# A change to a kernel

A Trainium2 kernel in raw Bass. Each change is traced through the code before it is run; then its result is given, and at the end why.

## The inputs

From the reference program:

~~~python
kernel_name = 'mk_adaln_ffn_d2_seqx_r8_3f1e5d'
~~~

The reference program's inputs, by name, type and shape:

~~~text
x: float32 [64, 32, 512]
itok_B_78_3631: int32 [64]
itok_B_2_6: int32 [64]
L0_cond_log_dt: float32 [32]
L0_cond_C: float32 [32, 64, 2]
L0_cond_log_A_real: float32 [32, 64]
L0_cond_A_imag: float32 [32, 64]
L0_cond_D: float32 [32]
L0_ffn_w1: float32 [1792, 512]
L0_ffn_w1_scale: float32 [14, 4]
L0_ffn_w3: float32 [1792, 512]
L0_ffn_w3_scale: float32 [14, 4]
L0_ffn_w2: float32 [512, 1792]
L0_ffn_w2_scale: float32 [4, 14]
L1_cond_W_gate: float32 [1376, 512]
L1_cond_W_up: float32 [1376, 512]
L1_cond_W_down: float32 [512, 1376]
L1_cond_A_gate: float32 [1, 16, 16, 512]
L1_cond_B_gate: float32 [1, 16, 1376, 16]
L1_cond_A_up: float32 [1, 16, 16, 512]
L1_cond_B_up: float32 [1, 16, 1376, 16]
L1_cond_A_down: float32 [1, 16, 16, 1376]
L1_cond_B_down: float32 [1, 16, 512, 16]
L1_ffn_W: float32 [512, 512]
L1_ffn_b: float32 [512]
~~~

## The kernel

This version passes the check below. Parts that the changes do not touch are left out, as marked.

~~~python
from contextlib import ExitStack
import numpy as np
import concourse.bass as bass
from concourse import mybir
F32 = mybir.dt.float32
F32R = mybir.dt.float32r
BF16 = mybir.dt.bfloat16
I32 = mybir.dt.int32
ALU = mybir.AluOpType
ACT = mybir.ActivationFunctionType
AX = mybir.AxisListType
P = 128
BATCH, HEADS, L = 64, 32, 512
TOK = BATCH * HEADS
KB = L // P
NT = 4
TT = TOK // NT
HPT = HEADS // NT
BPT = BATCH // NT
F0, F1 = 1792, 1376
NF0 = F0 // P
NF1 = -(-F1 // P)
NC0 = NF0 // 2
NC1 = -(-NF1 // 2)
EXP, RANK = 16, 16
GB = P // RANK
NG = BATCH // GB
NSUB = TOK // P
GT = GB * HEADS
NSTATE = 64
NA, NB = 16, 32
KROW = L + P
YD = 3
MAGIC = float(3 << 22)
LN2_HI, LN2_LO = 0.693359375, -2.12194440e-4
LOG2E = 1.4426950408889634
TWO_PI = 6.283185
EPS = 1e-5
def bc(ap, dim, n):
    ap = ap.unsqueeze(dim)
    shape = list(ap.shape)
    shape[dim] = n
    return ap.to_broadcast(shape)
def build(nc, x_t, par, d_row, length, idx, w0, sc0, w1, tab_a, tab_l, tab_bd, wq, bias, rowbase, out):
    with ExitStack() as top:
        scope = [top]
        def sb(name, shape, dt=F32):
            return scope[0].enter_context(nc.sbuf_tensor(name, shape, dt))
        def sem(name):
            return top.enter_context(nc.semaphore(name))
        krev = nc.dram_tensor("krev", (HEADS, KROW), F32, kind="Internal").ap()
        ps_gu = [top.enter_context(nc.psum_tensor(f"ps_gu{i}", [P, 512], F32))[:] for i in range(3)]
        ps_d = top.enter_context(nc.psum_tensor("ps_d", [P, 4, 512], F32))
        ps_t = top.enter_context(nc.psum_tensor("ps_t", [P, 512], F32))
        G_BANK, U_BANK = (0, 2), (1, 0)
        acc = sb("acc", [P, KB, TOK])
        a_hi = sb("a_hi", [P, KB, TOK], F32R)
# ... lines 58 to 62 left out
            dn_f = sb("dn_f", [P, 4, L])
# ... lines 64 to 66 left out
        raw = sb("raw", [P, 2, 3, L])
# ... lines 68 to 71 left out
        ident_f = sb("ident_f", [P, P])
# ... lines 73 to 84 left out
        def by_head(t):
            return t[:].rearrange("p k (b h) -> p k b h", h=HEADS)
        def past(eng, s, n):
            if not (isinstance(n, int) and n == 0):
                eng.wait_ge(s, n)
        def mm3(pe, out_ap, st_hi, st_lo, mv_hi, mv_lo, start, stop, skip=False):
            pe.matmul(out_ap, st_hi, mv_hi, start=start, stop=False, skip_group_check=skip)
            pe.matmul(out_ap, st_hi, mv_lo, start=False, stop=False, skip_group_check=skip)
            return pe.matmul(out_ap, st_lo, mv_hi, start=False, stop=stop, skip_group_check=skip)
# ... lines 94 to 106 left out
        s_ev, s_evk, s_x1h, s_x1l = sem("s_ev"), sem("s_evk"), sem("s_x1h"), sem("s_x1l")
# ... lines 108 to 115 left out
        e_b, e_cc, e_qm, e_wp, e_wm, e_wq, e_ss, e_am, e_rt, e_cl, e_qb, e_tp, e_qt = (sem(n) for n in (
            "e_b", "e_cc", "e_qm", "e_wp", "e_wm", "e_wq", "e_ss", "e_am", "e_rt", "e_cl", "e_qb", "e_tp", "e_qt"))
        e_w = [sem(f"e_w{i}") for i in range(2)]
        e_zf, e_xs, e_xt, e_y, e_yb, e_gb, e_op, e_od, e_out = (sem(n) for n in (
            "e_zf", "e_xs", "e_xt", "e_y", "e_yb", "e_gb", "e_op", "e_od", "e_out"))
        ss, am, ra, cc, dq = (sb(n, [P, NSUB]) for n in ("ss", "am", "ra", "cc", "dq"))
        with ExitStack() as layer0:
# ... lines 123 to 148 left out
            S = sb("S", [P, HEADS, NA])
# ... lines 150 to 173 left out
        zf = z_new[:, :, 0:2 * TT]
        qb = z_new[:].bitcast(BF16)[:, :, 4 * TT:6 * TT]
# ... lines 176 to 183 left out
        ad_lo = sb("ad_lo", [P, 2, 2 * P], F32R)
        b_lo = sb("b_lo", [P, 2, 2, 2 * P], F32R)
        with ExitStack() as last_stage:
            scope[0] = last_stage
            gb = sb("gb", [P, YD, L])
        scope[0] = top
        td = sb("td", [P, TOK])
        CL = NC0 + NC1 - 1
        M1, ML = NC0 * NT, CL * NT
        RL = ML - M1
        tdm = s_act[:, 1]
        bd_raw = raw[:, 1, 0:2]
        bd_hi = gu_hi[:, 1].rearrange("p a k n -> p a (k n)")
        bd_lo = gu_lo[:, 1].rearrange("p a k n -> p a (k n)")
        bias_sb = raw[:, 1, 2]
        x_sum = [dn_f[:, 1], dn_f[:, 3]]
        w_q = raw[:, 0, 0:2].rearrange("p a n -> p (a n)").bitcast(BF16).rearrange("p (k n) -> p k n", n=L)
        w_blk = [raw[:, i, 2] for i in range(2)]
        ps_y = [ps_gu[1], ps_gu[0]]
        q_bank = [ps_gu[2].bitcast(BF16), ps_t[:].bitcast(BF16)]
        o_rows = out.rearrange("b h n -> (b h) n")
        def x_tile(a, t, k):
            return a[:, k, :, t * HPT:(t + 1) * HPT]
        def lanes(t):
            return t[:, 0:2].rearrange("p a n -> p (a n)")
        def b_rows(f):
            return lr_raw[:, :, f * 2 * P:(f + 1) * 2 * P]
        def gather(pool, dst, table, group):
            return pool.indirect_dma_start(out=dst, out_offset=None, in_=table,
                                           in_offset=bass.IndirectOffsetOnAxis(ap=group, axis=0))
        with nc.Block() as block:
            @block.sync
            def _(sp):
# ... lines 217 to 221 left out
                for f in range(2):
                    sp.dma_start(raw[:, f].rearrange("p a n -> p (a n)"), w0[f]).then_inc(s_raw0[f], 16)
                sp.dma_start(acc[:], x_t).then_inc(s_x, 16)
                sp.dma_start(rowb[:], rowbase).then_inc(s_rb, 16)
# ... lines 226 to 241 left out
                def weights(c):
                    for f in range(2):
                        sp.wait_ge(s_wlg[f], c)
                        sp.wait_ge(s_wld[f], c)
                        sp.dma_start(raw[:, f].rearrange("p a n -> p (a n)"),
                                     w0[bass.ds(c * 2 + f, 1)].rearrange("a p n -> p (a n)")).then_inc(s_raw0[f], 16)
# ... lines 248 to 256 left out
                for f in range(2):
                    sp.wait_ge(s_wlg[f], NC0)
                    sp.wait_ge(s_wld[f], NC0)
                    sp.dma_start(raw[:, f].rearrange("p a n -> p (a n)"), w1[f]).then_inc(s_raw0[f], 16)
                with sp.Fori(NC0, CL) as c:
                    for f in range(2):
# ... lines 263 to 269 left out
                for k in range(KB):
                    if k >= 2:
                        sp.wait_ge(e_wq, k - 1)
                    sp.dma_start(w_blk[k % 2], wq[:, k]).then_inc(e_w[k % 2], 16)
                sp.wait_ge(e_wq, KB)
                sp.dma_start(bias_sb, bass.AP(tensor=bias.tensor, offset=0, ap=[[0, P], [1, L]])).then_inc(e_b, 16)
                for s in range(NSUB):
                    if s % 4 == 3:
# ... lines 278 to 283 left out
            def _(pool):
# ... lines 285 to 298 left out
                def link(ins):
                    pool_chain[0] += 1
                    ins.then_inc(s_plink, 1)
                    pool.wait_ge(s_plink, pool_chain[0])
                def ts(o, i, a, b, op0, op1=None):
                    link(pool.tensor_scalar(o, i, a, b, op0, op1) if op1 is not None
                         else pool.tensor_scalar(o, i, a, 0.0, op0, ALU.add))
                def tt(o, i, j, op):
                    link(pool.tensor_tensor(o, i, j, op))
                def stt(o, i, s, j, op0, op1):
                    ts(t2, i, s, None, op0)
                    tt(o, t2, j, op1)
                def poly_expm1(p, r):
                    ts(p, r, 1.0 / 5040, None, ALU.mult)
                    for c in (1.0 / 720, 1.0 / 120, 1.0 / 24, 1.0 / 6, 0.5, 1.0):
                        stt(p, p, c, r, ALU.add, ALU.mult)
# ... lines 315 to 363 left out
                pool.affine_select(out=lm, in_=lm, compare_op=ALU.is_ge, fill=0.0, base=RANK - 1,
                                   pattern=[[RANK, GB], [0, HEADS]], channel_multiplier=-1).then_inc(s_grid, 1)
                pool.memset(ident_f[:], 0.0).then_inc(s_id, 1)
                pool.wait_ge(s_id, 1)
                pool.affine_select(out=ident_f[:], in_=ident_f[:], compare_op=ALU.not_equal, fill=1.0, base=0,
# ... lines 369 to 386 left out
                def step(t):
                    for g in range(2):
                        gather(pool, lr_raw[:, g], tab_l, rows[:, 2 * t + g:2 * t + g + 1]).then_inc(r_l, 16)
                def lora_down_rows(t):
                    for g in range(2):
                        gather(pool, bd_raw[:, g], tab_bd, rows0[:, 2 * t + g:2 * t + g + 1]).then_inc(r_bd, 16)
# ... lines 393 to 403 left out
                        pool.sem_inc(r_turn, 1)
                        step(t)
                    pool.wait_ge(r_l, c * (32 * NT) + 32 * (NT - M1))
                    pool.sem_inc(r_turn, 1)
                    pool.tensor_scalar(rows[:], rows[:], float(EXP * RANK), 0.0, ALU.add, ALU.add).then_inc(r_next, 1)
                    pool.wait_ge(r_next, c + (1 - NC0))
                    pool.wait_ge(r_bl, c * NT + (NT - M1))
                    pool.wait_ge(r_lt, c * NT + (NT - M1))
                    pool.sem_inc(r_turn, 1)
                    step(0)
                pool.wait_ge(s_wlg[1], CL + 1)
                pool.wait_ge(s_wld[1], CL + 1)
                lora_down_rows(0)
                def x_sums(first, end):
                    for s in range(first, end):
                        if s >= 2:
                            pool.wait_ge(e_xt, s - 1)
                        sl = slice(s * P, (s + 1) * P)
                        pool.tensor_tensor(x_sum[s % 2].rearrange("p (k n) -> p k n", k=KB), a_hi[:, :, sl].bitcast(F32),
                                           a_lo[:, :, sl].bitcast(F32), ALU.add).then_inc(e_xs, 1)
                for t in range(1, NT):
                    pool.wait_ge(r_bl, RL + t)
                    pool.wait_ge(r_lt, RL + t)
                    step(t)
                    if t == 2:
                        pool.wait_ge(s_d[1], ML)
                    if t >= 2:
                        x_sums(4 * t - 8, 4 * t - 4)
                    pool.wait_ge(r_bdl, t)
                    lora_down_rows(t)
                x_sums(8, NSUB)
                for s in range(NSUB):
                    if s % 4 == 3:
                        continue
                    pool.wait_ge(e_gb, s + 1)
                    pool.wait_ge(s_ev, ML + s // 4 + 1)
                    pool.tensor_tensor(z[:, s], z[:, s], gb[:, s % YD], ALU.add).then_inc(e_op, 1)
            @block.tensor
            def _(pe):
                pe.wait_ge(s_sf, 4)
                pe.wait_ge(s_grid, 2)
                for t in range(NT):
                    pe.matmul(pk[:, t], onehot[:], dm[:, t * HPT:(t + 1) * HPT, :], start=True, stop=True)
                    for h in range(HPT):
                        last = pe.matmul(pk[:, t, h, :], S[:, t * HPT + h, :], Fm[:, t * HPT + h, :], start=False, stop=True,
                                         skip_group_check=True)
                    last.then_inc(s_kp, 1)
                pe.wait_ge(s_x, 16)
                pe.wait_ge(s_id, 2)
                def conv(t):
                    if t:
                        pe.wait_ge(s_T, 16 * (t + 1))
                    for q in range(4):
# ... lines 457 to 464 left out
                        for i in range(2):
                            hh = 2 * q + i
                            for d in range(KB):
                                last = pe.matmul(bank[:, i, d:KB, :], toep[:, hh, L - P * (d + 1):L - P * d],
                                                 acc4[:, 0:KB - d, :, t * HPT + hh], start=(d == 0), stop=True,
                                                 skip_group_check=True)
                        last.then_inc(s_conv, 1)
                def chunk(c, first, last_chunk):
                    for t in range(NT):
# ... lines 474 to 476 left out
                        for f in range(2):
# ... lines 478 to 481 left out
                            for k in range(KB):
                                mv = (a_hi4[:, k, :, t * HPT:(t + 1) * HPT], a_lo4[:, k, :, t * HPT:(t + 1) * HPT])
                                last = mm3(pe, ps_gu[G_BANK[f]], gu_hi[:, f, 0, k], gu_lo[:, f, 0, k], *mv,
                                           start=(k == 0), stop=(k == KB - 1))
                            last.then_inc(s_g[f], 1)
                            if f:
                                pe.wait_ge(s_silu[0], m + 1)
                            elif not (first and t == 0):
                                pe.wait_ge(s_mul[0], m)
                            for k in range(KB):
                                mv = (a_hi4[:, k, :, t * HPT:(t + 1) * HPT], a_lo4[:, k, :, t * HPT:(t + 1) * HPT])
                                last = mm3(pe, ps_gu[U_BANK[f]], gu_hi[:, f, 1, k], gu_lo[:, f, 1, k], *mv,
                                           start=(k == 0), stop=(k == KB - 1))
                            last.then_inc(s_u[f], 1)
                        if first and t + 1 < NT:
                            conv(t + 1)
# ... lines 498 to 512 left out
                def transposes(u, n):
                    pe.wait_ge(c_a[u], n * 16 + 16)
                    past(pe, c_al[u], n)
                    for j in range(2 * KB):
                        last = pe.transpose(a_bank[u][:, j * P:(j + 1) * P], ar_raw[:, u, j * P:(j + 1) * P], ident_f[:])
                    last.then_inc(c_tr[u], 1)
                def pair(i, last_pair):
                    for u in range(2):
# ... lines 521 to 528 left out
                        for w in range(2):
                            for k in range(KB):
                                if first and u == 0 and w == 0:
                                    pe.wait_ge(s_x1l, KB * (NT - 1) + k + 1)
                                last = mm3(pe, t_bank[u][:, w], ar_hi[:, u, w * KB + k], ar_lo[:, u, w * KB + k],
                                           a_hi[:, k, at], a_lo[:, k, at], start=(k == 0), stop=(k == KB - 1), skip=True)
                        last.then_inc(c_tp[u], 1)
                pe.wait_ge(s_ev, M1)
                transposes(0, 0)
                pair(0, False)
# ... lines 539 to 541 left out
                def gate_up(bank, w, f, slot, t, b_ready):
                    at = slice(t * TT, (t + 1) * TT)
                    for k in range(KB):
                        mm3(pe, bank, gu_hi[:, f, w, k], gu_lo[:, f, w, k], a_hi[:, k, at], a_lo[:, k, at],
                            start=(k == 0), stop=(k == KB - 1))
                    pe.wait_ge(r_bl, b_ready)
                    for g in range(2):
                        at = slice((2 * t + g) * GT, (2 * t + g + 1) * GT)
                        wn = slice(w * P, (w + 1) * P)
                        last = mm3(pe, bank[:, g * GT:(g + 1) * GT], b_hi[:, slot, g, wn], b_lo[:, slot, g, wn],
                                   t_hi[:, w, at], t_lo[:, w, at], start=False, stop=True, skip=True)
                    return last
                def transposes(bank, nf, r):
                    pe.wait_ge(r_l, r * 32 + 32)
                    for f in range(nf):
                        for g in range(2):
                            last = pe.transpose(bank[:, (2 * f + g) * P:(2 * f + g + 1) * P],
                                                lr_raw[:, g, (4 + f) * P:(5 + f) * P], ident_f[:])
                    last.then_inc(r_lt, 1)
                def down(nf, c, t, m):
                    for f in range(nf):
                        if t == 0:
                            pe.wait_ge(s_wld[f], c + 1)
                        pe.wait_ge(s_hl[f], m + 1)
                        if f == 0:
                            pe.wait_ge(s_ev, m)
                        for s in range(4):
                            sl = slice(s * P, (s + 1) * P)
                            last = mm3(pe, ps_d[:, s], h_hi[:, f, sl], h_lo[:, f, sl], dn_hi[:, f], dn_lo[:, f],
                                       start=(f == 0), stop=(f == nf - 1 and nf == 2), skip=True)
                    last.then_inc(s_d[1], 1)
                def lora_hidden(slots, m):
                    for f, slot in enumerate(slots):
                        pe.wait_ge(s_hl[f], m + 1)
                        for g in range(2):
                            sl = slice(g * P, (g + 1) * P)
                            last = mm3(pe, ps_t[:, g * GT:(g + 1) * GT], ad_hi[:, slot, sl], ad_lo[:, slot, sl],
                                       h_hi[:, f, g * GT:(g + 1) * GT], h_lo[:, f, g * GT:(g + 1) * GT],
                                       start=(f == 0 and g == 0), stop=(f == len(slots) - 1), skip=True)
                    last.then_inc(q_td, 1)
                pe.sem_inc(q_td, 1)
                with pe.Fori(NC0, CL) as c:
# ... lines 584 to 593 left out
                            else:
                                pe.wait_ge(s_mul[0], m)
                            gate_up(ps_gu[U_BANK[f]], 1, f, f, t, r + 1).then_inc(s_u[f], 1)
                            if f == 0:
                                pe.wait_ge(q_tev, r + 1)
                                transposes(ps_t, 2, r)
                        down(2, c, t, m)
                        pe.wait_ge(r_adl, r + 1)
                        lora_hidden((0, 1), m)
                def x_rows(t):
                    pe.wait_ge(e_zf, t + 1)
                    for s in range(4):
                        pe.wait_ge(e_xs, 4 * t + s + 1)
                        for k in range(KB):
                            sl = slice(k * P, (k + 1) * P)
                            last = pe.transpose(ps_d[:, s, sl], x_sum[s % 2][:, sl], ident_f[:])
                        last.then_inc(e_xt, 1)
                def quantised(t):
                    pe.wait_ge(r_adl, RL + min(t + 3, NT))
                    pe.wait_ge(q_tev, RL + (t + 3, t + 3, NT + 1, NT + 1)[t])
                    for j in range(2):
                        if t:
                            pe.wait_ge(e_qt, 2 * t - 1 + j)
                        pe.wait_ge(e_qb, 4 * t + 2 * j + 2)
                        for n in range(2 * KB):
                            last = pe.transpose(q_bank[j][:, n * P:(n + 1) * P], qb[:, j, n * P:(n + 1) * P], ident_b[:])
                        last.then_inc(e_tp, 1)
                def ahead(t):
                    m = ML + t
                    if t == 0:
                        pe.wait_ge(s_wlg[0], CL + 1)
# ... lines 625 to 644 left out
                def products(first, end):
                    for s in range(first, end):
                        t = s // 4
                        pe.wait_ge(e_qt, s // 2 + 1)
                        if s >= 2:
                            pe.wait_ge(e_yb, s - 1)
                        for k in range(KB):
                            at = (s % 2) * L + k * P
                            last = pe.matmul(ps_y[s % 2], q_t[:, (s % 4) // 2, t, at:at + P], w_q[:, k],
                                             start=(k == 0), stop=(k == KB - 1))
                        last.then_inc(e_y, 1)
                ahead(0)
                for t in range(NT):
# ... lines 658 to 668 left out
                    if t == NT - 1:
                        pe.wait_ge(e_wq, KB)
                        pe.wait_ge(s_mul[0], ML + NT)
                        pe.wait_ge(s_silu[0], ML + NT)
                        products(0, 2)
                    down(1, CL, t, m)
                    pe.wait_ge(r_tdl, t + 1)
                    pe.wait_ge(r_bdl, t + 1)
                    for s in range(4):
                        sl = slice(s * P, (s + 1) * P)
                        last = mm3(pe, ps_d[:, s], h_hi[:, 1, sl], h_lo[:, 1, sl], bd_hi[:, s // 2], bd_lo[:, s // 2],
                                   start=False, stop=True, skip=True)
                    last.then_inc(q_bd, 1)
                products(2, 3)
                quantised(2)
# ... lines 684 to 688 left out
            def _(act):
# ... lines 690 to 702 left out
                def conv_high(t):
                    for q in range(4):
                        h0 = t * HPT + 2 * q
                        act.wait_ge(s_cmul, 4 * t + q + 1)
                        act.activation(a_hi4[:, :, :, h0:h0 + 2].rearrange("p k b h -> p h k b"),
                                       ytmp[:, q % 2].rearrange("p h (k b) -> p h k b", k=KB), ACT.Copy).then_inc(s_yhi, 1)
# ... lines 709 to 746 left out
                def split(u, n):
                    act.wait_ge(c_tr[u], n + 1)
                    past(act, c_tp[u], n)
                    act.activation(ar_hi[:, u].rearrange("p k n -> p (k n)"), a_bank[u], ACT.Copy).then_inc(c_ah[u], 1)
                def pair(i, last_pair):
                    for u in range(2):
                        if not (last_pair and u):
                            split(1 - u, i + u)
                        act.wait_ge(c_tm[u], i + 1)
                        act.activation(t_hi[:, :, bass.ds(i * (2 * GT) + u * GT, GT)],
                                       tm[:, u].rearrange("p (a n) -> p a n", a=2), ACT.Copy).then_inc(c_th[u], 1)
                split(0, 0)
                pair(0, False)
# ... lines 760 to 762 left out
                def gate(f, m):
                    act.wait_ge(s_g[f], m + 1)
                    act.wait_ge(s_hl[f], m)
                    act.activation(s_act[:, f], ps_gu[G_BANK[f]], ACT.Silu).then_inc(s_silu[f], 1)
                def hidden_high(f, m, r):
                    act.wait_ge(s_mul[f], m + 1)
                    act.wait_ge(s_d[1], m)
                    act.wait_ge(q_td, r + 1)
                    act.activation(h_hi[:, f], s_act[:, f], ACT.Copy).then_inc(s_hh[f], 1)
                def down_rows(bank, slots, r):
                    act.wait_ge(r_lt, r + 1)
                    n = 2 * P * len(slots)
                    act.activation(ad_hi[:, slots[0]:slots[-1] + 1].rearrange("p f n -> p (f n)"), bank[:, 0:n],
                                   ACT.Copy).then_inc(r_adh, 1)
                def b_split(r):
                    act.wait_ge(r_l, r * 32 + 32)
                    for f in range(2):
                        act.activation(b_hi[:, f], b_rows(f), ACT.Copy).then_inc(r_bh, 1)
                act.wait_ge(c_tp[0], NG // 2)
                b_split(0)
                with act.Fori(NC0, CL) as c:
                    for t in range(NT):
# ... lines 785 to 787 left out
                        for f in range(2):
# ... lines 789 to 793 left out
                            if last_tile:
                                act.wait_ge(s_raw0[f], c * 16 + 32)
                                act.wait_ge(s_u[f], m + 1)
                                act.activation(gu_hi[:, f].rearrange("p a k n -> p (a k n)"), lanes(raw[:, f]),
                                               ACT.Copy).then_inc(s_whg[f], 1)
                        act.wait_ge(s_u[1], m + 1)
                        b_split(r + 1)
                        if last_tile:
                            act.wait_ge(s_d[1], m + 1)
                            for f in range(2):
                                act.activation(dn_hi[:, f], raw[:, f, 2], ACT.Copy).then_inc(s_whd[f], 1)
                def b_split_last(t):
                    act.wait_ge(r_l, (RL + t) * 32 + 32)
                    if t >= 2:
                        act.wait_ge(s_u[0], ML + t - 1)
                    act.activation(b_hi[:, t % 2], b_rows(0), ACT.Copy).then_inc(r_bh, 1)
                def bd_split(t):
                    act.wait_ge(r_bd, (t + 1) * 32)
                    act.wait_ge(s_u[1], ML)
                    if t:
                        act.wait_ge(q_bd, t)
                    act.activation(bd_hi, bd_raw, ACT.Copy).then_inc(r_bdh, 1)
                def statistics(t):
                    act.wait_ge(e_zf, t + 1)
                    for i in range(4):
                        s = 4 * t + i
                        if s >= 2:
                            act.wait_ge(e_ss, s - 1)
                        act.activation(junk[:, s % 2], zf[:, i // 2, (i % 2) * L:(i % 2 + 1) * L], ACT.Square,
                                       accum_out=ss[:, s:s + 1]).then_inc(e_ss, 1)
                    act.wait_ge(e_ss, 4 * t + 4)
                    act.activation(ra[:, 4 * t:4 * t + 4], ss[:, 4 * t:4 * t + 4], ACT.Sqrt, scale=1.0 / L,
                                   bias=epsb[:]).then_inc(e_rt, 1)
                def to_bf16(t, subs):
                    for i in subs:
                        v = zf[:, i // 2, (i % 2) * L:(i % 2 + 1) * L]
                        if i == subs[0]:
                            act.wait_ge(e_cc, t + 1)
                            for n in subs:
                                vn = zf[:, n // 2, (n % 2) * L:(n % 2 + 1) * L]
                                act.activation(vn, vn, ACT.Copy, scale=cc[:, 4 * t + n:4 * t + n + 1], bias=MAGIC).then_inc(e_qm, 1)
                        act.wait_ge(e_cl, 4 * t + i + 1)
                        if t == 0:
                            act.wait_ge(s_u[0], ML + 3)
                        else:
                            act.wait_ge(e_tp, 2 * t)
                        at = slice((i % 2) * L, (i % 2 + 1) * L)
                        act.activation(qb[:, i // 2, at], v, ACT.Copy, bias=-MAGIC).then_inc(e_qb, 1)
                def keep_quantised(t):
                    for j in range(2):
                        act.wait_ge(e_tp, 2 * t + j + 1)
                        act.activation(q_t[:, j, t], q_bank[j], ACT.Copy).then_inc(e_qt, 1)
                def start(t):
                    gate(0, ML + t)
                    act.wait_ge(q_td, RL + t if t >= 2 else RL + 1)
                    down_rows(ps_gu[2], (t % 2,), RL + t)
                start(0)
                hidden_high(0, ML, RL)
                b_split_last(1)
                bd_split(0)
                start(1)
                for t in range(NT):
                    act.wait_ge(r_tdm, t + 1)
                    if t:
                        act.wait_ge(q_bd, t)
                    act.activation(h_hi[:, 1], tdm, ACT.Copy).then_inc(r_tdh, 1)
                    if t + 1 < NT:
                        hidden_high(0, ML + t + 1, RL + t + 1)
                    if t + 2 < NT:
                        b_split_last(t + 2)
                    if t:
                        to_bf16(t - 1, (2, 3))
                    if t + 1 < NT:
                        bd_split(t + 1)
                    if t >= 2:
                        keep_quantised(t - 1)
                    statistics(t)
                    if t == 1:
                        keep_quantised(0)
                    if t + 2 < NT:
                        start(t + 2)
                    if t + 1 < NT:
                        to_bf16(t, (0, 1))
                def gelu(first, end):
                    for s in range(first, end):
                        act.wait_ge(e_yb, s + 1)
                        if s >= YD:
                            v = s - YD
                            if v % 4 == 3:
                                act.wait_ge(e_od, v // 4 + 1)
                            else:
                                act.wait_ge(e_op, v - v // 4 + 1)
                        act.activation(gb[:, s % YD], yb[:, s % YD], ACT.Gelu).then_inc(e_gb, 1)
                gelu(0, YD)
                to_bf16(3, (0, 1, 2, 3))
                keep_quantised(3)
                gelu(YD, NSUB)
            @block.vector
            def _(dve):
                def link(ins):
                    chain[0] += 1
                    ins.then_inc(s_chain, 1)
                    dve.wait_ge(s_chain, chain[0])
                def ts(o, i, a, b, op0, op1=None):
                    link(dve.tensor_scalar(o, i, a, b, op0, op1) if op1 is not None
                         else dve.tensor_scalar(o, i, a, None, op0))
                def tt(o, i, j, op):
                    link(dve.tensor_tensor(o, i, j, op))
                def stt(o, i, s, j, op0, op1):
                    link(dve.scalar_tensor_tensor(out=o, in0=i, scalar=s, in1=j, op0=op0, op1=op1))
                def poly_expm1(p, r):
                    ts(p, r, 1.0 / 5040, None, ALU.mult)
                    for c in (1.0 / 720, 1.0 / 120, 1.0 / 24, 1.0 / 6, 0.5, 1.0):
                        stt(p, p, c, r, ALU.add, ALU.mult)
                def exp32(o, i, n):
                    xc, k, r, p = (t[:, 0:n] for t in tmp)
                    ki = kint[:, 0:n]
                    ts(xc, i, -87.0, 88.0, ALU.max, ALU.min)
                    ts(k, xc, LOG2E, MAGIC, ALU.mult, ALU.add)
                    ts(k, k, MAGIC, None, ALU.subtract)
                    stt(r, k, -LN2_HI, xc, ALU.mult, ALU.add)
                    stt(r, k, -LN2_LO, r, ALU.mult, ALU.add)
                    poly_expm1(p, r)
                    ts(ki, k, 127.0, float(1 << 23), ALU.add, ALU.mult)
                    stt(o, p, 1.0, ki.bitcast(F32), ALU.add, ALU.mult)
# ... lines 919 to 973 left out
                def low_half(t, q):
                    j = 4 * t + q
                    h0 = t * HPT + 2 * q
                    dve.wait_ge(s_yhi, j + 1)
                    hv = a_hi4[:, :, :, h0:h0 + 2].rearrange("p k b h -> p h k b").bitcast(F32)
                    dve.tensor_tensor(a_lo4[:, :, :, h0:h0 + 2].rearrange("p k b h -> p h k b"),
                                      ytmp[:, q % 2].rearrange("p h (k b) -> p h k b", k=KB), hv, ALU.subtract).then_inc(s_ylo, 1)
                def masked(t):
                    for q in range(4):
                        dve.wait_ge(s_conv, 4 * t + q + 1)
                        if 4 * t + q >= 2:
                            dve.wait_ge(s_yhi, 4 * t + q - 1)
                            dve.wait_ge(s_ylo, 4 * t + q - 1)
                        dve.tensor_tensor(ytmp[:, q % 2], conv_bank[q % 2].rearrange("p (i n) -> p i n", i=2),
                                          bc(cmask[:].rearrange("p k b -> p (k b)"), 1, 2), ALU.mult).then_inc(s_cmul, 1)
                        if q:
                            low_half(t, q - 1)
                    low_half(t, 3)
# ... lines 992 to 1044 left out
                def split(u, n):
                    dve.wait_ge(c_ah[u], n + 1)
                    dve.tensor_tensor(ar_lo[:, u].rearrange("p k n -> p (k n)"), a_bank[u],
                                      ar_hi[:, u].rearrange("p k n -> p (k n)").bitcast(F32), ALU.subtract).then_inc(c_al[u], 1)
                def pair(i, last_pair):
                    for u in range(2):
                        if not (last_pair and u):
                            split(1 - u, i + u)
                        dve.wait_ge(c_tp[u], i + 1)
                        past(dve, c_tl[u], i)
                        dve.tensor_tensor(tm[:, u].rearrange("p (a n) -> p a n", a=2), t_bank[u],
                                          bc(lmask[:], 1, 2), ALU.mult).then_inc(c_tm[u], 1)
                        dve.wait_ge(c_th[u], i + 1)
                        at = bass.ds(i * (2 * GT) + u * GT, GT)
                        dve.tensor_tensor(t_lo[:, :, at], tm[:, u].rearrange("p (a n) -> p a n", a=2),
                                          t_hi[:, :, at].bitcast(F32), ALU.subtract).then_inc(c_tl[u], 1)
# ... lines 1061 to 1065 left out
                def link(ins):
                    chain[0] += 1
                    ins.then_inc(s_chain, 1)
                    dve.wait_ge(s_chain, chain[0])
                def up(f, m):
                    dve.wait_ge(s_u[f], m + 1)
                    dve.wait_ge(s_silu[f], m + 1)
                    dve.tensor_tensor(s_act[:, f], s_act[:, f], ps_gu[U_BANK[f]], ALU.mult).then_inc(s_mul[f], 1)
                def hidden_low(f, m):
                    dve.wait_ge(s_hh[f], m + 1)
                    dve.tensor_tensor(h_lo[:, f], s_act[:, f], h_hi[:, f].bitcast(F32), ALU.subtract).then_inc(s_hl[f], 1)
                def down_rows(bank, slots, r):
                    dve.wait_ge(r_adh, r + 1)
                    n = 2 * P * len(slots)
                    sl = slice(slots[0], slots[-1] + 1)
                    dve.tensor_tensor(ad_lo[:, sl].rearrange("p f n -> p (f n)"), bank[:, 0:n],
                                      ad_hi[:, sl].rearrange("p f n -> p (f n)").bitcast(F32), ALU.subtract).then_inc(r_adl, 1)
                def td_add(t, r):
                    dve.wait_ge(q_td, r + 2)
                    ts = td[:, t * TT:(t + 1) * TT]
                    dve.tensor_tensor(ts, ts, ps_t[:], ALU.add).then_inc(q_tev, 1)
                def b_split(n):
                    for f in range(2):
                        dve.wait_ge(r_bh, n + f + 1)
                        ins = dve.tensor_tensor(b_lo[:, f], b_rows(f), b_hi[:, f].bitcast(F32), ALU.subtract)
                        ins.then_inc(r_bl, 1) if f else ins.then_inc(r_bl0, 1)
# ... lines 1092 to 1094 left out
                with dve.Fori(NC0, CL) as c:
                    for t in range(NT):
# ... lines 1097 to 1111 left out
                        zt = z[:, 4 * t:4 * t + 4]
                        dve.tensor_tensor(zt, zt, ps_d[:], ALU.add).then_inc(s_ev, 1)
                        td_add(t, r)
                        if last_tile:
# ... lines 1116 to 1119 left out
                def b_split_last(t):
                    dve.wait_ge(r_bh, 2 * RL + 2 + t)
                    dve.tensor_tensor(b_lo[:, t % 2], b_rows(0), b_hi[:, t % 2].bitcast(F32), ALU.subtract).then_inc(r_bl, 1)
                def bd_split(t):
                    dve.wait_ge(r_bdh, t + 1)
                    dve.tensor_tensor(bd_lo, bd_raw, bd_hi.bitcast(F32), ALU.subtract).then_inc(r_bdl, 1)
                def ternary(k):
                    w = w_blk[k % 2]
                    dve.wait_ge(e_w[k % 2], 16 * (k // 2 + 1))
                    link(dve.tensor_scalar(w, w, w_inv[:], MAGIC, ALU.mult, ALU.add))
                    link(dve.tensor_scalar(w, w, MAGIC, 1.0, ALU.subtract, ALU.min))
                    dve.tensor_scalar(w_q[:, k], w, -1.0, None, ALU.max).then_inc(e_wq, 1)
                def factors(t):
                    q = slice(4 * t, 4 * t + 4)
                    dve.wait_ge(e_rt, t + 1)
                    link(dve.reciprocal(ra[:, q], ra[:, q]))
                    link(dve.tensor_tensor(am[:, q], am[:, q], ra[:, q], ALU.mult))
                    link(dve.tensor_scalar(am[:, q], am[:, q], EPS, None, ALU.max))
                    link(dve.reciprocal(cc[:, q], am[:, q]))
                    dve.scalar_tensor_tensor(out=cc[:, q], in0=cc[:, q], scalar=127.0, in1=ra[:, q],
                                             op0=ALU.mult, op1=ALU.mult).then_inc(e_cc, 1)
                    link(dve.tensor_scalar(dq[:, q], am[:, q], wm[:], 1.0 / 127, ALU.mult, ALU.mult))
                def clip(t, subs):
                    for i in subs:
                        v = zf[:, i // 2, (i % 2) * L:(i % 2 + 1) * L]
                        dve.wait_ge(e_qm, 4 * t + i + 1)
                        dve.tensor_scalar(v, v, MAGIC + 127.0, MAGIC - 128.0, ALU.min, ALU.max).then_inc(e_cl, 1)
                def finish(t):
                    dve.wait_ge(q_bd, t + 1)
                    if t:
                        dve.wait_ge(e_qb, 4 * t)
                    zt = z[:, 4 * t:4 * t + 4]
                    zv = zf.rearrange("p j (i n) -> p j i n", n=L)
                    dve.tensor_tensor(zv, zt.rearrange("p (j i) n -> p j i n", i=2),
                                      ps_d[:].rearrange("p (j i) n -> p j i n", i=2), ALU.add).then_inc(e_zf, 1)
                    if t + 1 < NT:
                        bd_split(t + 1)
                    dve.wait_ge(e_zf, t + 1)
                    dve.tensor_reduce(am[:, 4 * t:4 * t + 4].rearrange("p (j i) -> p j i", i=2), zv, AX.X, ALU.max,
                                      apply_absolute_value=True).then_inc(e_am, 1)
                    dve.wait_ge(e_xt, 4 * t + 4)
                    dve.tensor_tensor(zt.rearrange("p (j i) n -> p j i n", i=2), zv,
                                      ps_d[:].rearrange("p (j i) n -> p j i n", i=2), ALU.add).then_inc(s_ev, 1)
                def logits(first, end):
                    for s in range(first, end):
                        dve.wait_ge(e_y, s + 1)
                        if s >= YD:
                            dve.wait_ge(e_gb, s - YD + 1)
                        dve.scalar_tensor_tensor(out=yb[:, s % YD], in0=ps_y[s % 2], scalar=dq[:, s:s + 1], in1=bias_sb,
                                                 op0=ALU.mult, op1=ALU.add).then_inc(e_yb, 1)
                        v = s - YD + 1
                        if v >= 0 and v % 4 == 3:
                            whole(v)
                def whole(s):
                    dve.wait_ge(e_gb, s + 1)
                    dve.tensor_tensor(z[:, s], z[:, s], gb[:, s % YD], ALU.add).then_inc(e_od, 1)
                dve.wait_ge(e_wp, 1)
                link(dve.tensor_scalar(wm[:], ps_gu[2][:, 0:1], 1.0 / (L * L), EPS, ALU.mult, ALU.max))
                dve.reciprocal(w_inv[:], wm[:]).then_inc(e_wm, 1)
# ... lines 1179 to 1186 left out
                for t in range(NT):
# ... lines 1188 to 1193 left out
                    if t:
                        dve.wait_ge(r_tdl, t)
                    dve.tensor_tensor(tdm.rearrange("p (g n) -> p g n", g=2),
                                      td[:, t * TT:(t + 1) * TT].rearrange("p (g n) -> p g n", g=2),
                                      bc(lmask[:], 1, 2), ALU.mult).then_inc(r_tdm, 1)
                    dve.wait_ge(r_tdh, t + 1)
                    dve.tensor_tensor(h_lo[:, 1], tdm, h_hi[:, 1].bitcast(F32), ALU.subtract).then_inc(r_tdl, 1)
                    if t + 1 < NT:
                        hidden_low(0, m + 1)
                    if t + 2 < NT:
                        b_split_last(t + 2)
                    if t == 0:
                        for k in range(2, KB):
                            ternary(k)
                    else:
                        clip(t - 1, (2, 3))
                    if t == NT - 1:
                        dve.wait_ge(e_b, 16)
                        logits(0, 2)
                    finish(t)
                    if t + 1 < NT:
                        factors(t)
                        clip(t, (0, 1))
                logits(2, YD)
                factors(3)
                clip(3, (0, 1, 2, 3))
                logits(YD, NSUB)
                whole(NSUB - 1)
def kernel(**inputs):
    import concourse.bacc as bacc
    from concourse.bass_utils import run_bass_kernel_spmd
    a = {k: np.asarray(v) for k, v in inputs.items()}
    def stack2(v):
        return np.concatenate([v, v], axis=0)
    def padded(v, axis, n):
        shape = list(v.shape)
        shape[axis] = n
        w = np.zeros(shape, v.dtype)
        w[tuple(slice(0, k) for k in v.shape)] = v
        return w
    def by_block(w, rows_reversed):
        w = w.reshape(-1, P, KB, P)
        if rows_reversed:
            w = w[..., ::-1]
        return w.transpose(0, 3, 2, 1).reshape(-1, P, KB * P)
    def slots(gate, up, down, rows_reversed):
        return np.stack([by_block(gate, rows_reversed), by_block(up, rows_reversed),
                         down.reshape(L, -1, P).transpose(1, 2, 0)], axis=2).reshape(-1, P, 3 * L)
    lay = {
        "x_t": a["x"].reshape(TOK, L).T.reshape(KB, P, TOK).transpose(1, 0, 2),
        "par": stack2(np.stack([np.broadcast_to(a["L0_cond_log_dt"][None, :], (NSTATE, HEADS)),
                                a["L0_cond_log_A_real"].T, a["L0_cond_A_imag"].T,
                                a["L0_cond_C"][..., 0].T, a["L0_cond_C"][..., 1].T], axis=1)),
        "d_row": a["L0_cond_D"][None, :],
        "length": a["itok_B_78_3631"],
        "idx": a["itok_B_2_6"],
        "w0": slots(a["L0_ffn_w1"], a["L0_ffn_w3"], a["L0_ffn_w2"], True),
        "sc0": np.concatenate([a["L0_ffn_w1_scale"], a["L0_ffn_w3_scale"], a["L0_ffn_w2_scale"].T], axis=1),
        "w1": slots(padded(a["L1_cond_W_gate"], 0, 2 * NC1 * P), padded(a["L1_cond_W_up"], 0, 2 * NC1 * P),
                    padded(a["L1_cond_W_down"], 1, 2 * NC1 * P), False),
        "tab_a": np.stack([a["L1_cond_A_gate"][0], a["L1_cond_A_up"][0]], axis=2).reshape(EXP * RANK, 2 * L),
        "tab_l": np.concatenate([
            padded(np.stack([a["L1_cond_B_gate"][0], a["L1_cond_B_up"][0]], axis=1), 2, 2 * NC1 * P)
            .reshape(EXP, 2, NC1, 2, P, RANK).transpose(2, 0, 5, 3, 1, 4).reshape(NC1, EXP, RANK, 4 * P),
            padded(a["L1_cond_A_down"][0], 2, 2 * NC1 * P)
            .reshape(EXP, RANK, NC1, 2 * P).transpose(2, 0, 1, 3)], axis=3).reshape(NC1 * EXP * RANK, 6 * P),
        "tab_bd": a["L1_cond_B_down"][0].transpose(0, 2, 1).reshape(EXP * RANK, L),
        "wq": a["L1_ffn_W"].T.reshape(KB, P, L).transpose(1, 0, 2),
        "bias": a["L1_ffn_b"][None, :],
        "rowbase": np.repeat((np.arange(P)[:, None] % RANK).astype(np.int32), NG, axis=1),
    }
    nc = bacc.Bacc("TRN2", target_bir_lowering=False, num_devices=1)
    arrays, args = {}, []
    for name, v in lay.items():
        v = np.ascontiguousarray(v)
        arrays["in_" + name] = v
        args.append(nc.dram_tensor("in_" + name, v.shape, mybir.dt.from_np(v.dtype), kind="ExternalInput").ap())
    args.append(nc.dram_tensor("out_0", (BATCH, HEADS, L), F32, kind="ExternalOutput").ap())
    build(nc, *args)
    r = run_bass_kernel_spmd(nc, [arrays], core_ids=[0])
    return r.results[0]["out_0"]
~~~

## The check

Each version is built for the chip and then run in the instruction-level simulator with its race detector on. The run must end, and the outputs must be finite and agree with the reference within bounds. A version can fail by a data race, a semaphore race, a deadlock, NaN or inf, wrong values, a read of memory that it has not written, or a refusal by the build. The simulator fills memory that was never written with NaN and refuses most reads of bytes that still belong to an earlier tile.

## Change 1, to the kernel above

~~~diff
--- before.py
+++ after.py
@@ -196,7 +196,7 @@
         bd_hi = gu_hi[:, 1].rearrange("p a k n -> p a (k n)")
         bd_lo = gu_lo[:, 1].rearrange("p a k n -> p a (k n)")
         bias_sb = raw[:, 1, 2]
-        x_sum = [dn_f[:, 1], dn_f[:, 3]]
+        x_sum = [dn_f[:, 1], dn_f[:, 3], raw[:, 0, 2]]
         w_q = raw[:, 0, 0:2].rearrange("p a n -> p (a n)").bitcast(BF16).rearrange("p (k n) -> p k n", n=L)
         w_blk = [raw[:, i, 2] for i in range(2)]
         ps_y = [ps_gu[1], ps_gu[0]]
@@ -416,10 +416,12 @@
                 lora_down_rows(0)
                 def x_sums(first, end):
                     for s in range(first, end):
-                        if s >= 2:
-                            pool.wait_ge(e_xt, s - 1)
+                        if s >= 3:
+                            pool.wait_ge(e_xt, s - 2)
+                        elif s == 2:
+                            pool.wait_ge(e_wq, KB)
                         sl = slice(s * P, (s + 1) * P)
-                        pool.tensor_tensor(x_sum[s % 2].rearrange("p (k n) -> p k n", k=KB), a_hi[:, :, sl].bitcast(F32),
+                        pool.tensor_tensor(x_sum[s % 3].rearrange("p (k n) -> p k n", k=KB), a_hi[:, :, sl].bitcast(F32),
                                            a_lo[:, :, sl].bitcast(F32), ALU.add).then_inc(e_xs, 1)
                 for t in range(1, NT):
                     pool.wait_ge(r_bl, RL + t)
@@ -606,7 +608,7 @@
                         pe.wait_ge(e_xs, 4 * t + s + 1)
                         for k in range(KB):
                             sl = slice(k * P, (k + 1) * P)
-                            last = pe.transpose(ps_d[:, s, sl], x_sum[s % 2][:, sl], ident_f[:])
+                            last = pe.transpose(ps_d[:, s, sl], x_sum[s % 3][:, sl], ident_f[:])
                         last.then_inc(e_xt, 1)
                 def quantised(t):
                     pe.wait_ge(r_adl, RL + min(t + 3, NT))
@@ -824,21 +826,23 @@
                     act.wait_ge(e_ss, 4 * t + 4)
                     act.activation(ra[:, 4 * t:4 * t + 4], ss[:, 4 * t:4 * t + 4], ACT.Sqrt, scale=1.0 / L,
                                    bias=epsb[:]).then_inc(e_rt, 1)
-                def to_bf16(t, subs):
-                    for i in subs:
-                        v = zf[:, i // 2, (i % 2) * L:(i % 2 + 1) * L]
-                        if i == subs[0]:
-                            act.wait_ge(e_cc, t + 1)
-                            for n in subs:
-                                vn = zf[:, n // 2, (n % 2) * L:(n % 2 + 1) * L]
-                                act.activation(vn, vn, ACT.Copy, scale=cc[:, 4 * t + n:4 * t + n + 1], bias=MAGIC).then_inc(e_qm, 1)
+                def z_sub(i):
+                    return zf[:, i // 2, (i % 2) * L:(i % 2 + 1) * L]
+                def scaled(t):
+                    act.wait_ge(e_cc, t + 1)
+                    act.wait_ge(s_ev, ML + t + 1)
+                    for i in range(4):
+                        act.activation(z_sub(i), z_sub(i), ACT.Copy, scale=cc[:, 4 * t + i:4 * t + i + 1],
+                                       bias=MAGIC).then_inc(e_qm, 1)
+                def to_bf16(t):
+                    for i in range(4):
                         act.wait_ge(e_cl, 4 * t + i + 1)
                         if t == 0:
                             act.wait_ge(s_u[0], ML + 3)
                         else:
                             act.wait_ge(e_tp, 2 * t)
                         at = slice((i % 2) * L, (i % 2 + 1) * L)
-                        act.activation(qb[:, i // 2, at], v, ACT.Copy, bias=-MAGIC).then_inc(e_qb, 1)
+                        act.activation(qb[:, i // 2, at], z_sub(i), ACT.Copy, bias=-MAGIC).then_inc(e_qb, 1)
                 def keep_quantised(t):
                     for j in range(2):
                         act.wait_ge(e_tp, 2 * t + j + 1)
@@ -862,7 +866,7 @@
                     if t + 2 < NT:
                         b_split_last(t + 2)
                     if t:
-                        to_bf16(t - 1, (2, 3))
+                        to_bf16(t - 1)
                     if t + 1 < NT:
                         bd_split(t + 1)
                     if t >= 2:
@@ -873,7 +877,7 @@
                     if t + 2 < NT:
                         start(t + 2)
                     if t + 1 < NT:
-                        to_bf16(t, (0, 1))
+                        scaled(t)
                 def gelu(first, end):
                     for s in range(first, end):
                         act.wait_ge(e_yb, s + 1)
@@ -884,8 +888,10 @@
                             else:
                                 act.wait_ge(e_op, v - v // 4 + 1)
                         act.activation(gb[:, s % YD], yb[:, s % YD], ACT.Gelu).then_inc(e_gb, 1)
-                gelu(0, YD)
-                to_bf16(3, (0, 1, 2, 3))
+                gelu(0, 1)
+                scaled(3)
+                gelu(1, YD)
+                to_bf16(3)
                 keep_quantised(3)
                 gelu(YD, NSUB)
             @block.vector
@@ -1157,9 +1163,13 @@
                     dve.wait_ge(e_zf, t + 1)
                     dve.tensor_reduce(am[:, 4 * t:4 * t + 4].rearrange("p (j i) -> p j i", i=2), zv, AX.X, ALU.max,
                                       apply_absolute_value=True).then_inc(e_am, 1)
+                    if t == NT - 1:
+                        factors(t)
                     dve.wait_ge(e_xt, 4 * t + 4)
                     dve.tensor_tensor(zt.rearrange("p (j i) n -> p j i n", i=2), zv,
                                       ps_d[:].rearrange("p (j i) n -> p j i n", i=2), ALU.add).then_inc(s_ev, 1)
+                    if t < NT - 1:
+                        factors(t)
                 def logits(first, end):
                     for s in range(first, end):
                         dve.wait_ge(e_y, s + 1)
@@ -1206,17 +1216,13 @@
                         for k in range(2, KB):
                             ternary(k)
                     else:
-                        clip(t - 1, (2, 3))
+                        clip(t - 1, range(4))
                     if t == NT - 1:
                         dve.wait_ge(e_b, 16)
                         logits(0, 2)
                     finish(t)
-                    if t + 1 < NT:
-                        factors(t)
-                        clip(t, (0, 1))
+                clip(3, range(4))
                 logits(2, YD)
-                factors(3)
-                clip(3, (0, 1, 2, 3))
                 logits(YD, NSUB)
                 whole(NSUB - 1)
 def kernel(**inputs):
~~~

### Trace

1. The hunks, in order.
 - `x_sum` gains a third buffer, `raw[:, 0, 2]`, the bytes of `w_blk[0]`.
 - Pool `x_sums`: index `s % 3`; waits are `e_wq >= KB` at s=2 and `e_xt >= s - 2` from s=3.
 - PE `x_rows`: index `s % 3`.
 - ACT `to_bf16(t, subs)` becomes `scaled(t)` (in-place scale of four `zf` blocks, `e_qm`) and `to_bf16(t)` (four writes of `qb`, `e_qb`). `scaled` gains a wait on `s_ev`.
 - ACT loop: `to_bf16(t - 1)` does all four blocks in iteration t; `scaled(t)` ends the iteration. Tail: `gelu(0, 1)`, `scaled(3)`, `gelu(1, YD)`, `to_bf16(3)`.
 - DVE: `factors` moves into `finish`, and for t=3 goes ahead of the `e_xt` wait; clips regroup to `range(4)`; `clip(3)` goes ahead of `logits(2, YD)`.

2. Shape and extent of the third buffer. `raw` is [P, 2, 3, L] F32, so `raw[:, 0, 2]` is [P, 512], which is KB*P, as the rearrange needs. `w_q` is `raw[:, 0, 0:2]`, 1024 words or 2048 bf16 values, exactly 4 x 512, so it ends where slot 2 begins. `bias_sb` is `raw[:, 1, 2]`, in the other half. Pool writes SBUF from SBUF and PE reads SBUF, both allowed. No memory is added.

3. Could a weight block still be in `raw[:, 0, 2]` when Pool writes s=2? The last DMA into it is k=2; `ternary(2)` waits `e_w[0] >= 32`, rewrites it twice, then reads it into `w_q[:, 2]` with `e_wq`. Pool waits `e_wq >= 4`. Each of the four ternaries adds 1, so the count includes `ternary(2)`'s last read. The older use, `dn_hi` from `raw[:, f, 2]`, precedes the loads of `wq`. The printed SP lines put nothing in the slot afterwards: only the bias, in the other half. Closed by `pool.wait_ge(e_wq, KB)`.

4. Rotation by hand, with `e_xt` counting rows transposed. s=3 reuses buffer 0 and waits 1 (row 0 read). s=4 reuses buffer 1 and waits 2. s=5 reuses buffer 2 and waits 3, so row 2 is out. s=15 uses buffer 0, last held by row 12, and waits 13. PE waits `e_xs >= 4t + s + 1` and must use the same index. Inside `x_rows(t)` the index is the local s, 0 to 3, while Pool's s is global. Row 4 (t=1, local 0): Pool writes buffer 4 % 3 = 1; PE reads `x_sum[s % 3]` with s=0, buffer 0.

5. Is PE's s really local? The code has `for s in range(4):` with `pe.wait_ge(e_xs, 4 * t + s + 1)` and `ps_d[:, s, sl]`, so it is. With two buffers, 4t + s and s agree modulo 2; modulo 3 they agree only when 4t is a multiple of 3, that is t=0 and t=3.
 - t=0: PE 0,1,2,0 and Pool 0,1,2,0, equal.
 - t=1: Pool rows 4 to 7 go to 1,2,0,1; PE reads 0,1,2,0.
 - t=2: Pool rows 8 to 11 go to 2,0,1,2; PE reads 0,1,2,0.
 - t=3: Pool rows 12 to 15 go to 0,1,2,0; PE reads 0,1,2,0.
 So for t=1 and t=2 PE transposes the wrong rows into `ps_d`, which `finish` adds to z as the residual.

6. Is it merely wrong, or also unordered? Row 4: PE waits `e_xs >= 5` and reads buffer 0, which holds row 3 (s=3). Pool's next write to buffer 0 is row 6, which waits `e_xt >= 4`. That wait is met once row 3 is transposed, the last row of t=0. PE's row-4 transposes raise `e_xt` to 5 only on completion. So Pool's write of row 6 into buffer 0 requires `e_xt >= 4` only, while PE's read of buffer 0 for row 4 follows that same event. Nothing orders the two.

7. Can Pool really be there? `x_sums(4, 8)` runs at Pool t=3. Row 5 waits `e_xt >= 3`, row 6 waits 4, row 7 waits 5. PE's `x_rows(1)` waits `e_zf >= 2` and `e_xs >= 5`. Pool needs no signal from the row-4 read to write row 6: it may write it before, during or after. The same holds for local s=1: PE reads buffer 1 for row 5 after `e_xs >= 6`; Pool's row 7 writes buffer 1 after `e_xt >= 5`, which is met by row 4's completion, not row 5's. For local s=2, PE reads buffer 2 after `e_xs >= 7`; it holds row 5, and its next writer is row 8, which waits `e_xt >= 6`, met before row 6's read completes. All three pairs lack an order. The race needs no luck with time if the detector judges by semaphore order; the values for t=1 and t=2 are wrong on any schedule.

8. The quantised path, for completeness. `scaled(t)` overwrites `zf`; DVE's last read of `zf` is the add that raises `s_ev`, and ACT waits `s_ev >= ML + t + 1`. For t=3, `e_cc` now comes before that add, so the `s_ev` wait is what orders it. `clip` waits `e_qm >= 4t + i + 1`, `to_bf16` waits `e_cl`, and `finish(t + 1)` waits `e_qb >= 4(t + 1)`, all four blocks. Ordered.

9. Does the reordered tail lock up? `factors(3)` waits `e_rt >= 4`, hence `statistics(3)`, hence `keep_quantised(2)` and PE's `quantised(2)`; that needs `e_qb` 12, given by `to_bf16(2)` in ACT's iteration 3 after `clip(2)`, which DVE issued earlier. `products(2, 3)` needs `e_yb >= 1`, from `logits(0, 2)` ahead of `finish(3)`. `gelu(0, 1)` needs the same count. `scaled(3)` then frees `clip(3)`, and `logits(2, YD)` frees `gelu(1, YD)`. No cycle in the printed lines. Part of PE's tail is left out.

10. Does `factors(3)` read `am` too soon after the reduce? The linked `reciprocal` on `ra` is waited for before `am` is read, and the Trainium skill (PSUM page) gives VectorE's queue as strict FIFO, so the reduce is behind that completion.

11. Weighing. The ACT and DVE regrouping holds. The faulty access is PE's `x_sum[s % 3][:, sl]`, indexed by the local row while Pool indexes by the global row. It gives wrong residual rows for t=1 and t=2 on every schedule, and also reads buffers that Pool may rewrite with no wait between. The race detector meets the unordered pair (row-4 read against row-6 write) during the run, before outputs are compared. The forecast is therefore a data race first, with wrong values as what would remain if the detector did not stop the run.

Verdict before the run: it fails with a data race (chance of passing: 2 in 100).

### Result

The version failed with a data race.

~~~text
RaceCondition: Single-core race (core 0)
READ(dn_f) without proper synchronization with prior op WRITE(dn_f) which is Pool instruction #166, but this READ is only synchronized with Pool instructions through #164.
Prior Instruction I-523 :  PL TensorTensor wait:S[e_xt]>=4 out=[dt.float32@dn_f_set+512:[[2048, 128], [1, 512]]] in=[dt.float32@a_hi_set+768:[[8192, 128], [2048, 4], [1, 128]], dt.float32@a_lo_set+768:[[8192, 128], [2048, 4], [1, 128]]] op=AluOpType.add  update:S[e_xs]++1
Current Instruction I-2893 :  PE Matmult wait:S[e_xs]>=5 out=[dt.float32@ps_d_set:[[2048, 128], [1, 128]]] in=[dt.float32@ident_f_set:[[128, 128], [1, 128]], dt.float32@dn_f_set+512:[[2048, 128], [1, 128]]] start_tensor_calc=True stop_tensor_calc=True is_transpose=True tile_size=(128, 128) tile_position=(0, 0) 
~~~

## Trying a fix

Step 6 of the trace found this pair: I-523, Pool's write of row 6 (`a_hi` offset 768, wait `e_xt` >= 4), and I-2893, PE's row-4 read of `dn_f` offset 512 (wait `e_xs` >= 5). The index must be the global row modulo 3.

~~~diff
--- before.py
+++ after.py
@@ -609,5 +609,5 @@
                         for k in range(KB):
                             sl = slice(k * P, (k + 1) * P)
-                            last = pe.transpose(ps_d[:, s, sl], x_sum[s % 3][:, sl], ident_f[:])
+                            last = pe.transpose(ps_d[:, s, sl], x_sum[(4 * t + s) % 3][:, sl], ident_f[:])
                         last.then_inc(e_xt, 1)
                 def quantised(t):
~~~

PE now reads row 4 from buffer 1, which `e_xs` >= 5 publishes, and Pool rewrites that buffer at row 7 only after `e_xt` >= 5. The same arithmetic holds for every row. No count or space changes. A second fault could still hide in the regrouped `scaled`, `clip` and `factors` paths or in the left-out PE tail, but their printed waits close without a cycle, so passing is likely. Chance of passing: 88 in 100.

The patched version passed the check.

The run confirms that PE and Pool now name the same buffer for each row; the patched version was not run on a chip. The patch cures the fault: it adds no wait and gives up no part of the change, so the third buffer stays. The printed code shows no other reader of `x_sum` to mend. The regrouped `scaled`, `clip` and `factors` passed along with it, but no run tested those hunks alone.

## Why change 1 failed

The counts `e_xs` and `e_xt` are per row, so they protect a buffer of `x_sum` only if Pool and PE name the same buffer for each row. The rule comes from the code and the message.

In the original kernel `s % 2` was safe on PE's local s because 4t is even.

A chip would be harmed too: by the code, rows of t=1 and t=2 get another row's sum, whichever side goes first (not run on a chip).

The trace in hindsight. Steps 4 to 6 decided it.

Step 8 needs a correction where it says "DVE's last read of `zf` is the add that raises `s_ev`". `clip` reads and rewrites `zf` later, after `e_qm`; the add is the last DVE read before `scaled`. The conclusion of that step stands.

Steps 3 and 9 lean on left-out lines: `ternary(0)` and `ternary(1)`, and PE's placing of `x_rows(3)`.

The patched version, which changes one line, settles in the simulator the doubts of steps 8 to 10 about the regrouped clips and `factors`. The wrong residuals that step 11 expected behind the race come from the same line, and the patched version lacks them.

To carry over. When a change alters the number of rotating buffers, compare the index on both sides over every outer trip: a local index that agrees with the global one modulo 2 need not agree modulo 3.
